# A change to a kernel

A Trainium2 kernel in Tile for eight cores. Each change is traced through the code before it is run; then its result is given, and at the end why.

## The inputs

From the reference program:

~~~python
kernel_name = 'mk_recurrent_d1_jaxref_r4_7fe1a6'
~~~

The reference program's inputs, by name, type and shape, before any split over the cores:

~~~text
L0_attn_u: bfloat16 [8, 1024, 256]
L0_attn_in_proj_w: bfloat16 [1156, 256]
L0_attn_conv_w: bfloat16 [640, 4]
L0_attn_conv_b: bfloat16 [640]
L0_attn_dt_bias: bfloat16 [4]
L0_attn_A_log: bfloat16 [4]
L0_attn_D: bfloat16 [4]
L0_attn_rms_w: bfloat16 [512]
L0_attn_out_w: bfloat16 [256, 512]
L0_ffn_gate_w: bfloat16 [16, 256]
L0_ffn_w_gate: bfloat16 [16, 256, 128]
L0_ffn_w_up: bfloat16 [16, 256, 128]
L0_ffn_w_down: bfloat16 [16, 128, 256]
L0_ffn_ws_gate: bfloat16 [256, 128]
L0_ffn_ws_up: bfloat16 [256, 128]
L0_ffn_ws_down: bfloat16 [128, 256]
~~~

## The kernel

This version passes the check below.

~~~python
from contextlib import ExitStack
import concourse.bass as bass
import concourse.tile as tile
from concourse import mybir
from concourse.libnrt import (
    PhysicalAddress,
    get_dma_mask_from_physical,
    logical_to_physical_core_id,
)
AF = mybir.ActivationFunctionType
OP = mybir.AluOpType
BF = mybir.dt.bfloat16
F32 = mybir.dt.float32
I32 = mybir.dt.int32
U32 = mybir.dt.uint32
AX = mybir.AxisListType
ET = mybir.EngineType
L = 1024
H = 256
NH = 4
E = 16
CUT = 5
CAPS = (128, 80)
NS = [E * n for n in CAPS]
PIECES = [(0, 2), (2, 4), (4, 6), (6, 8)]
def input_shard_spec():
    return {"L0_attn_u": (("core_a", "core_b", "hbm"), None, None)}
def kernel(tc, ins, outs):
    nc = tc.nc
    out = outs[0]
    u = ins["L0_attn_u"]
    V, S, G, T = nc.vector, nc.scalar, nc.gpsimd, nc.tensor
    order = mybir.DependencyInfo(mybir.DependencyClass.NoSync, mybir.DependencyReason.DATA)
    def after(inst, dep):
        tc.add_manual_dep(inst.ins, dep.ins.name, order, reason="engine order")
    with (
        tc.tile_pool(name="const", bufs=1) as cp,
        tc.tile_pool(name="work", bufs=2) as wp,
        tc.tile_pool(name="xp", bufs=3) as xp,
        tc.tile_pool(name="rp", bufs=1) as rp,
        tc.tile_pool(name="yp", bufs=3) as yp4,
        tc.tile_pool(name="ps", bufs=6, space=bass.MemoryType.PSUM) as pp,
        tc.tile_pool(name="pst", bufs=2, space=bass.MemoryType.PSUM) as pt,
        tc.manual_schedule(),
    ):
        def mm():
            return pp.tile([128, 512], F32, name="mm")
        def tpb():
            return pt.tile([128, 1024], BF, name="tpb")
        def shared_slot(name, n):
            return rp.tile([128, n], BF, name=name)[:]
        wi = ins["L0_attn_in_proj_w"]
        x = cp.tile([128, 8, H], BF, name="x")
        small = cp.tile([20, H], BF, name="small")
        cw = cp.tile([128, 5, 4], BF, name="cw")
        hv = cp.tile([128, 3, NH], BF, name="hv")
        winp = shared_slot("r4b", 2304).rearrange("p (e h) -> p e h", h=H)
        cbT = cp.tile([128, 5], BF, name="cbT")
        ow = cp.tile([128, 2, 512], BF, name="ow")
        rmsw = cp.tile([128, 4], BF, name="rmsw")
        W = cp.tile([128, E + 1, 3, 256], BF, name="W")
        xs = [nc.dram_tensor(f"xs{i}", [NS[i], H], BF) for i in range(2)]
        eo = [nc.dram_tensor(f"eo{i}", [NS[i], H], BF) for i in range(2)]
        Lm = cp.tile([128, 8, NH, 128], BF, name="Lm")
        zz = cp.tile([128, H], BF, name="zz")
        ones = cp.tile([128, 128], BF, name="ones")
        V.memset(ones[:], 1.0)
        V.memset(zz[:].bitcast(U32), 0)
        for c in range(0, 8, 2):
            (nc.sync, nc.scalar)[c // 2 % 2].dma_start(
                out=x[:, c : c + 2, :],
                in_=u[0, c * 128 : (c + 2) * 128, :].rearrange("(c p) h -> p c h", p=128),
            )
        nc.scalar.dma_start(out=cw[:], in_=ins["L0_attn_conv_w"][:, :].rearrange("(e p) k -> p e k", p=128))
        nc.sync.dma_start(out=small[0:16, :], in_=ins["L0_ffn_gate_w"][:, :])
        nc.sync.dma_start(out=small[16:20, :], in_=wi[1152:1156, :])
        nc.sync.dma_start(out=winp[:, 4:9, :], in_=wi[512:1152, :].rearrange("(e p) h -> p e h", p=128))
        for i, nm in enumerate(("dt_bias", "A_log")):
            nc.sync.dma_start(out=hv[:, i, :], in_=ins["L0_attn_" + nm][:].partition_broadcast(128))
        nc.sync.dma_start(out=winp[:, 0:4, :], in_=wi[0:512, :].rearrange("(e p) h -> p e h", p=128))
        for i in range(2):
            nc.sync.dma_start(out=xs[i][:, :].rearrange("(p b) h -> p b h", p=128), in_=zz[:, None, :].broadcast_to([128, NS[i] // 128, H]))
        nc.sync.dma_start(out=hv[:, 2, :], in_=ins["L0_attn_D"][:].partition_broadcast(128))
        nc.sync.dma_start(out=cbT[:], in_=ins["L0_attn_conv_b"][:].rearrange("(e p) -> p e", p=128))
        for i, sh in enumerate(("gate", "up")):
            nc.sync.dma_start(out=W[:, E, i], in_=ins["L0_ffn_ws_" + sh][:, :].rearrange("(p k) m -> p (k m)", k=2))
            nc.sync.dma_start(out=W[:, 0:E, i], in_=ins["L0_ffn_w_" + sh][:].rearrange("e (p k) m -> p e (k m)", k=2))
        nc.sync.dma_start(out=rmsw[:], in_=ins["L0_attn_rms_w"][:].rearrange("(c p) -> p c", p=128))
        nc.sync.dma_start(out=ow[:], in_=ins["L0_attn_out_w"][:, :].rearrange("(o p) c -> p o c", p=128))
        ident = cp.tile([128, 128], BF, name="ident")
        tri = cp.tile([128, 128], BF, name="tri")
        ustr = cp.tile([128, 128], BF, name="ustr")
        slt = cp.tile([128, 128], BF, name="slt")
        zb = cp.tile([128, 128], BF, name="zb")
        hm = cp.tile([128, 8], F32, name="hm")
        eps5 = cp.tile([128, 1], F32, name="eps5")
        V.memset(eps5[:], 1e-5)
        V.memset(zb[:], 0.0)
        LT = cp.tile([128, 4, 128], BF, name="LT")
        rhsL = cp.tile([128, 2, 8, 128], BF, name="rhsL")
        Csp = cp.tile([128, 4, 2, 4, 8], BF, name="Csp")
        pj = shared_slot("pj", 5 * (L + 3)).rearrange("p (e i) -> p e i", e=5)
        CT0 = cp.tile([128, L], BF, name="CT0")
        BwZ, Ss = [], []
        for i in range(2):
            BwZ.append(cp.tile([128, NH, 128], BF, name=f"BwZ{i}"))
        for i in range(7):
            Ss.append(cp.tile([128, NH, 128], BF, name=f"S{i}"))
        V.memset(Csp[:], 0.0)
        V.memset(LT[0:32], 1.0)
        V.memset(pj[:, :, 0:3], 0.0)
        V.memset(hm[:], -0.5)
        capc = cp.tile([1, 2], F32, name="capc")
        for i in range(2):
            V.memset(capc[:, i : i + 1], CAPS[i] + 0.5)
        V.memset(CT0[64:128, :], 0.0)
        for i in range(2):
            V.memset(BwZ[i][:, :, 0:64], 0.0)
        ioe = cp.tile([128, E], F32, name="ioe")
        off1 = cp.tile([128, 8, E], F32, name="off1")
        base1 = cp.tile([1, 8, E], BF, name="base1")
        G.affine_select(out=ident[:], in_=ones[:], pattern=[[-1, 128]], compare_op=OP.is_equal, fill=0.0, base=0, channel_multiplier=1)
        G.affine_select(out=slt[:], in_=ones[:], pattern=[[1, 128]], compare_op=OP.is_gt, fill=0.0, base=0, channel_multiplier=-1)
        G.iota(ioe[:], pattern=[[1, E]], base=0, channel_multiplier=0, allow_small_or_imprecise_dtypes=True)
        for n, cs in zip(CAPS, (slice(0, CUT), slice(CUT, 8))):
            G.iota(off1[:, cs], pattern=[[0, cs.stop - cs.start], [n, E]], base=n, channel_multiplier=0, allow_small_or_imprecise_dtypes=True)
            G.iota(base1[:, cs], pattern=[[0, cs.stop - cs.start], [n, E]], base=0, channel_multiplier=0, allow_small_or_imprecise_dtypes=True)
        G.affine_select(out=tri[:], in_=ones[:], pattern=[[1, 128]], compare_op=OP.is_ge, fill=0.0, base=0, channel_multiplier=-1)
        G.affine_select(out=ustr[:], in_=ones[:], pattern=[[-1, 128]], compare_op=OP.is_gt, fill=0.0, base=0, channel_multiplier=1)
        sel3 = cp.tile([64, 3, 8], F32, name="sel3")
        for r in (0, 32):
            G.affine_select(out=sel3[r : r + 32], in_=ones[r : r + 32, 0:24].rearrange("p (k a) -> p k a", k=3), pattern=[[-8, 3], [-1, 8]], compare_op=OP.is_equal, fill=0.0, base=0, channel_multiplier=1)
        sel = cp.tile([64, 8], BF, name="sel")
        G.tensor_tensor(out=sel3[:, 0], in0=sel3[:, 0], in1=sel3[:, 1], op=OP.add)
        G.tensor_tensor(out=sel[:], in0=sel3[:, 0], in1=sel3[:, 2], op=OP.add)
        selb = cp.tile([64, 8, 128], BF, name="selb")
        G.tensor_copy(out=selb[:], in_=sel[:, :, None].broadcast_to([64, 8, 128]))
        mA = cp.tile([64, 128], BF, name="mA")
        mB = cp.tile([64, 128], BF, name="mB")
        A2 = cp.tile([64, 128], BF, name="A2")
        G.affine_select(out=A2[:], in_=ones[0:64, :], pattern=[[1, 128]], compare_op=OP.is_ge, fill=0.0, base=0, channel_multiplier=-2)
        G.affine_select(out=mA[:], in_=A2[:], pattern=[[-1, 128]], compare_op=OP.is_ge, fill=0.0, base=1, channel_multiplier=2)
        G.affine_select(out=mB[:], in_=zb[0:64, :], pattern=[[1, 128]], compare_op=OP.is_ge, fill=-32768.0, base=0, channel_multiplier=-2)
        G.tensor_copy(out=LT[64:128], in_=mA[:, None, :].broadcast_to([64, 4, 128]))
        for i in range(2):
            G.tensor_copy(out=rhsL[64:128, i], in_=mB[:, None, :].broadcast_to([64, 8, 128]))
        dg = cp.tile([128, 20, 128], BF, name="dg")
        DI = cp.tile([128, NH, 128], BF, name="DI")
        st = cp.tile([128, 8, 6], F32, name="st")
        mv = cp.tile([128, 8, 2], F32, name="mv")
        rstd = cp.tile([128, 8], F32, name="rstd")
        nmean = cp.tile([128, 8], F32, name="nmean")
        xT = shared_slot("r4", 2048).rearrange("p (a b) -> p a b", a=2)
        xn = shared_slot("r4c", 2048).rearrange("p (c h) -> p c h", h=H)
        xnT = cp.tile([128, 2, L], BF, name="xnT")
        WT = cp.tile([128, 2, 1152], BF, name="WT")
        gdT = cp.tile([128, 2, 20], BF, name="gdT")
        for c in range(9):
            if c < 8:
                V.bn_stats(out=st[:, c, :], in_=x[:, c, :])
            if c > 0:
                V.bn_aggr(out=mv[:, c - 1, :], in_=st[:, c - 1, :])
        V.tensor_scalar(out=nmean[:], in0=mv[:, :, 0], scalar1=-1.0, scalar2=None, op0=OP.mult)
        S.activation(rstd[:, 0:1], eps5[:], AF.Sqrt)
        def transpose_tokens(src, dst, q, copy):
            ps = tpb()
            for hh in range(2):
                for c in range(4):
                    T.transpose(ps[:, (hh * 4 + c) * 128 : (hh * 4 + c + 1) * 128], src[:, q * 4 + c, hh::2], ident[:])
            copy(out=dst[:, :, q * 512 : (q + 1) * 512], in_=ps[:].rearrange("p (a b) -> p a b", a=2))
        transpose_tokens(x, xT, 0, S.copy)
        ps = tpb()
        for hh in range(2):
            T.transpose(ps[:, hh * 20 : hh * 20 + 20], small[:, hh::2], ident[0:20, 0:20])
        S.copy(out=gdT[:], in_=ps[:, 0:40].rearrange("p (a b) -> p a b", a=2))
        S.activation(rstd[:], mv[:, :, 1], AF.Sqrt, bias=eps5[:])
        transpose_tokens(x, xT, 1, S.copy)
        V.reciprocal(out=rstd[:], in_=rstd[:])
        for c in (0, 5, 1, 6, 2, 7, 3, 4):
            (V if c < 5 else G).tensor_scalar(out=xn[:, c, :], in0=x[:, c, :], scalar1=nmean[:, c : c + 1], scalar2=rstd[:, c : c + 1], op0=OP.add, op1=OP.mult)
        def weights(e0, ne, copy):
            ps = tpb()
            for hh in range(2):
                for e in range(ne):
                    T.transpose(ps[:, (hh * ne + e) * 128 : (hh * ne + e + 1) * 128], winp[:, e0 + e, hh::2], ident[:])
            copy(out=WT[:, :, e0 * 128 : (e0 + ne) * 128], in_=ps[:, 0 : 256 * ne].rearrange("p (a b) -> p a b", a=2))
        G.affine_select(out=dg[:], in_=cw[:].rearrange("p e k -> p (e k)")[:, :, None].broadcast_to([128, 20, 128]), pattern=[[0, 20], [-1, 128]], compare_op=OP.is_equal, fill=0.0, base=0, channel_multiplier=1)
        G.affine_select(out=DI[:], in_=hv[:, 2, :, None].broadcast_to([128, NH, 128]), pattern=[[0, NH], [-1, 128]], compare_op=OP.is_equal, fill=0.0, base=0, channel_multiplier=1)
        weights(7, 2, S.copy)
        sgps = mm()
        for hh in range(2):
            T.matmul(sgps[:, 0:16], lhsT=ones[:], rhs=gdT[:, hh, 0:16], start=(hh == 0), stop=(hh == 1))
        lps = mm()
        for c in range(8):
            for hh in range(2):
                T.matmul(lps[:, c * E : (c + 1) * E], lhsT=xT[:, hh, c * 128 : (c + 1) * 128], rhs=gdT[:, hh, 0:16], start=(hh == 0), stop=(hh == 1))
        lg = cp.tile([128, 8, E], F32, name="lg")
        V.tensor_tensor(out=lg[:], in0=sgps[:, None, 0:16].broadcast_to([128, 8, E]), in1=nmean[:, :, None].broadcast_to([128, 8, E]), op=OP.mult)
        V.tensor_tensor(out=lg[:], in0=lg[:], in1=lps[:, 0:128].rearrange("p (c e) -> p c e", c=8), op=OP.add)
        mx = cp.tile([128, 8, 8], F32, name="mx")
        ix = cp.tile([128, 8, 8], U32, name="ix")
        for c in range(8):
            V.max(out=mx[:, c, :], in_=lg[:, c, :])
        for c in range(8):
            V.max_index(out=ix[:, c, :], in_max=mx[:, c, :], in_values=lg[:, c, :])
        ixf = cp.tile([128, 8, 2], F32, name="ixf")
        V.tensor_copy(out=ixf[:], in_=ix[:, :, 0:2])
        oh = cp.tile([128, 2, 8, E], BF, name="oh")
        for k in range(2):
            V.tensor_tensor(out=oh[:, k], in0=ioe[:, None, :].broadcast_to([128, 8, E]), in1=ixf[:, :, k : k + 1].broadcast_to([128, 8, E]), op=OP.is_equal)
        ohf = cp.tile([128, 2, 8, E], F32, name="ohf")
        msk = cp.tile([128, 8, E], BF, name="msk")
        V.tensor_tensor(out=msk[:], in0=oh[:, 0], in1=oh[:, 1], op=OP.add)
        transpose_tokens(xn, xnT, 0, S.copy)
        transpose_tokens(xn, xnT, 1, S.copy)
        weights(4, 3, S.copy)
        dps = mm()
        for c in range(8):
            for hh in range(2):
                T.matmul(dps[:, c * NH : (c + 1) * NH], lhsT=xnT[:, hh, c * 128 : (c + 1) * 128], rhs=gdT[:, hh, 16:20], start=(hh == 0), stop=(hh == 1))
        dtr = cp.tile([128, 8, NH], F32, name="dtr")
        V.tensor_tensor(out=dtr[:], in0=dps[:, 0:32].rearrange("p (c h) -> p c h", c=8), in1=hv[:, None, 0, :].broadcast_to([128, 8, NH]), op=OP.add)
        sg = cp.tile([128, 8, 2], F32, name="sg")
        V.tensor_tensor(out=sg[:], in0=mx[:, :, 0:2], in1=rstd[:, :, None].broadcast_to([128, 8, 2]), op=OP.mult)
        V.tensor_scalar(out=sg[:], in0=sg[:], scalar1=-87.0, scalar2=None, op0=OP.max)
        def in_proj(e, q, copy):
            ps = mm()
            for hh in range(2):
                T.matmul(ps[:], lhsT=WT[:, hh, 512 + e * 128 : 640 + e * 128], rhs=xnT[:, hh, q * 512 : (q + 1) * 512], start=(hh == 0), stop=(hh == 1))
            copy(out=pj[:, e, 3 + q * 512 : 3 + (q + 1) * 512], in_=ps[:])
        rps = mm()
        nps = mm()
        def rank_matmuls():
            T.matmul(rps[:, 0:128], lhsT=slt[:], rhs=msk[:].rearrange("p c e -> p (c e)"), start=True, stop=False, skip_group_check=True)
            T.matmul(rps[:, 0:128], lhsT=ones[0:1, :], rhs=base1[:].rearrange("p c e -> p (c e)"), start=False, stop=False, skip_group_check=True)
            for c in range(7):
                end = CUT if c < CUT else 8
                if c + 1 < end:
                    T.matmul(rps[:, (c + 1) * E : end * E].rearrange("p (c e) -> p c e", e=E), lhsT=ones[:], rhs=msk[:, c, None, :].broadcast_to([128, end - 1 - c, E]), start=False, stop=(c == 6), skip_group_check=True)
            for q, cs in enumerate((range(CUT), range(CUT, 8))):
                for c in cs:
                    T.matmul(nps[:, q * E : (q + 1) * E], lhsT=ones[:], rhs=msk[:, c, :], start=(c == cs[0]), stop=(c == cs[-1]))
        rank_matmuls()
        S.activation(dtr[:], dtr[:], AF.Softplus)
        ea = cp.tile([128, NH], F32, name="ea")
        S.activation(ea[:], hv[:, 1, :], AF.Exp)
        S.activation(sg[:], sg[:], AF.Exp, scale=-1.0)
        in_proj(4, 0, S.copy)
        rk = cp.tile([128, 8, E], F32, name="rk")
        rkp = rps[:, 0:128].rearrange("p (c e) -> p c e", c=8)
        V.tensor_tensor(out=rk[:], in0=rkp, in1=off1[:], op=OP.is_ge)
        V.scalar_tensor_tensor(out=rk[:], in0=rk[:], scalar=8192.0, in1=rkp, op0=OP.mult, op1=OP.add)
        rk2 = cp.tile([128, 2, 8, E], F32, name="rk2")
        V.tensor_tensor(out=rk2[:], in0=oh[:], in1=rk[:, None].broadcast_to([128, 2, 8, E]), op=OP.mult)
        posf = cp.tile([128, 2, 8], F32, name="posf")
        V.reduce_sum(out=posf[:], in_=rk2[:], axis=AX.X)
        pos = cp.tile([128, 2, 8], I32, name="pos")
        V.tensor_copy(out=pos[:], in_=posf[:])
        for i in range(2):
            V.tensor_scalar(out=rhsL[32:64, i], in0=selb[32:64], scalar1=-1.0, scalar2=None, op0=OP.mult)
        dta = cp.tile([128, 8, NH], F32, name="dta")
        V.tensor_tensor(out=dta[:], in0=dtr[:], in1=ea[:, None, :].broadcast_to([128, 8, NH]), op=OP.mult)
        V.tensor_scalar(out=dta[:], in0=dta[:], scalar1=-1.0, scalar2=-87.0, op0=OP.mult, op1=OP.max)
        dap = cp.tile([128, 2, 32], BF, name="dap")
        V.tensor_copy(out=dap[:, 0], in_=dta[:].rearrange("p c h -> p (c h)"))
        V.tensor_tensor(out=dap[:, 1], in0=dta[:].rearrange("p c h -> p (c h)"), in1=dap[:, 0], op=OP.subtract)
        for c in range(8):
            for k in range(2):
                i = G.indirect_dma_start(out=xs[int(c >= CUT)][:, :], out_offset=bass.IndirectOffsetOnAxis(ap=pos[:, k, c : c + 1], axis=0), in_=xn[:, c, :], in_offset=None, oob_is_err=False)
                if c not in (0, CUT) or k > 0:
                    tc.declare_no_dep(i.ins, group=f"sc{int(c >= CUT)}", reason="distinct rows")
                tc.add_to_no_dep_group(f"sc{int(c >= CUT)}", i.ins)
        in_proj(4, 1, S.copy)
        in_proj(0, 0, S.copy)
        cps = mm()
        for i, w in ((2, tri), (0, ustr), (1, ones)):
            for part in range(2):
                T.matmul(cps[:, i * 32 : (i + 1) * 32], lhsT=w[:], rhs=dap[:, part], start=(part == 0), stop=(part == 1))
        cum = cps[:, 64:96].rearrange("p (q a) -> p q a", q=4)
        r1 = cp.tile([128, 4, 8], F32, name="r1")
        V.tensor_copy(out=Csp[:, :, :, 0, :], in_=cum[:, :, None, :].broadcast_to([128, 4, 2, 8]))
        V.tensor_tensor(out=r1[:], in0=cum, in1=Csp[:, :, 0, 0, :], op=OP.subtract)
        V.tensor_copy(out=Csp[:, :, :, 1, :], in_=r1[:, :, None, :].broadcast_to([128, 4, 2, 8]))
        V.tensor_tensor(out=Csp[:, :, :, 2, :], in0=r1[:, :, None, :].broadcast_to([128, 4, 2, 8]), in1=Csp[:, :, :, 1, :], op=OP.subtract)
        V.tensor_copy(out=ohf[:], in_=oh[:])
        top = cp.tile([1, 2], F32, name="top")
        V.reduce_max(out=top[:], in_=nps[0:1, 0 : 2 * E].rearrange("p (q e) -> p q e", q=2), axis=AX.X)
        V.tensor_tensor(out=top[:], in0=top[:], in1=capc[:], op=OP.is_gt)
        over = cp.tile([1, 1], I32, name="over")
        V.reduce_max(out=over[:], in_=top[:], axis=AX.X)
        posg = cp.tile([128, 2, 8], I32, name="posg")
        V.tensor_copy(out=posg[:], in_=pos[:])
        in_proj(1, 0, S.copy)
        dec = cp.tile([128, 2, 8, NH], F32, name="dec")
        ec16 = cp.tile([128, 32], BF, name="ec16")
        S.activation(ec16[:], cps[:, 64:96], AF.Exp)
        S.activation(dec[:].rearrange("p a c h -> p (a c h)"), cps[:, 0:64], AF.Exp)
        wz = []
        weights(0, 4, lambda out, in_: wz.append((out, in_)))
        in_proj(2, 0, S.copy)
        ps = tpb()
        T.transpose(ps[0:32, 512:640], ec16[:], ident[:])
        for q in range(4):
            T.transpose(ps[0:64, q * 128 : (q + 1) * 128], Csp[:, q].rearrange("p d k a -> p (d k a)"), ident[:])
        segT = cp.tile([32, 512], BF, name="segT")
        V.tensor_copy(out=segT[:], in_=ps[0:32, 0:512])
        S.copy(out=LT[32:64].rearrange("p q i -> p (q i)"), in_=ps[32:64, 0:512])
        def seg_mask(q, a=0, b=8):
            V.tensor_tensor(out=rhsL[0:32, q % 2, a:b], in0=selb[0:32, a:b], in1=segT[:, None, q * 128 : (q + 1) * 128].broadcast_to([32, b - a, 128]), op=OP.mult)
        seg_mask(0, 0, 4)
        seg_mask(0, 4, 8)
        seg_mask(1)
        ecT = cp.tile([32, 128], BF, name="ecT")
        S.copy(out=ecT[:], in_=ps[0:32, 512:640])
        ecd = nc.dram_tensor("ecd", [32, 128], BF)
        nc.sync.dma_start(out=ecd[:, :], in_=ecT[:])
        nc.sync.dma_start(out=W[:, E, 2], in_=ins["L0_ffn_ws_down"][:, :])
        nc.sync.dma_start(out=W[:, 0:E, 2], in_=ins["L0_ffn_w_down"][:].rearrange("e p h -> p e h"))
        ecb = cp.tile([128, 8, NH, 128], BF, name="ecb")
        in_proj(3, 0, S.copy)
        for c in range(8):
            ps = mm()
            T.matmul(ps[:], lhsT=LT[:, c // 2, :], rhs=rhsL[:, c // 2 % 2, (c % 2) * 4 : (c % 2) * 4 + 4, :].rearrange("p a i -> p (a i)"), start=True, stop=True)
            S.activation(Lm[:, c].rearrange("p h i -> p (h i)"), ps[:], AF.Exp)
            if c in (1, 3):
                seg_mask(c // 2 + 2)
            if c % 2:
                in_proj(c // 2, 1, V.tensor_copy)
        NG = 8
        xbs, xts, ams = {}, {}, {}
        def ex_load(g):
            n = CAPS[g // 4]
            xbs[g] = xp.tile([128, 4, H], BF, name="xb")
            r = g % 4 * 4 * n
            nc.sync.dma_start(out=xbs[g][0:n], in_=xs[g // 4][r : r + 4 * n, :].rearrange("(b p) h -> p b h", p=n))
        for g in range(3):
            ex_load(g)
        nc.sync.dma_start(out=ecb[:].rearrange("p c h i -> p (c h i)"), in_=ecd[:, :].flatten().partition_broadcast(128))
        ye = cp.tile([128, 4096], BF, name="ye")[:].rearrange("p (c k h) -> p c k h", c=8, k=2)
        Wf = W[:].rearrange("p e w m -> p (e w m)")
        some = nc.values_load(over[0:1, 0:1], min_val=0, max_val=1, skip_runtime_bounds_check_because="a comparison")
        with tc.If(some > 0):
            V.memset(ye[:], 0.0)
            with tc.For_i(0, E) as e:
                for q in range(2):
                    gu = (mm(), mm())
                    for w in range(2):
                        for hh in range(2):
                            T.matmul(gu[w][:], lhsT=Wf[:, bass.ds(e * 768 + (w * 256 + hh * 128), 128)], rhs=xnT[:, hh, q * 512 : (q + 1) * 512], start=(hh == 0), stop=(hh == 1))
                    a = wp.tile([128, 512], BF, name="a")
                    S.activation(a[:], gu[0][:], AF.Silu)
                    V.tensor_tensor(out=a[:], in0=a[:], in1=gu[1][:], op=OP.mult)
                    for c in range(q * 4, q * 4 + 4):
                        o = mm()
                        T.matmul(o[:, 0:H], lhsT=a[:, c % 4 * 128 : (c % 4 + 1) * 128], rhs=Wf[:, bass.ds(e * 768 + 512, 256)], start=True, stop=True)
                        for k in range(2):
                            V.scalar_tensor_tensor(out=ye[:, c, k, :], in0=o[:, 0:H], scalar=ohf[:, k, c, bass.ds(e, 1)], in1=ye[:, c, k, :], op0=OP.mult, op1=OP.add)
            V.memset(posg[:], 16384)
        V.tensor_scalar(out=sg[:], in0=sg[:], scalar1=1.0, scalar2=None, op0=OP.add)
        V.reciprocal(out=sg[:], in_=sg[:])
        ssum = cp.tile([128, 8], F32, name="ssum")
        V.tensor_tensor(out=ssum[:], in0=sg[:, :, 0], in1=sg[:, :, 1], op=OP.add)
        V.tensor_scalar(out=ssum[:], in0=ssum[:], scalar1=1e-20, scalar2=None, op0=OP.add)
        V.reciprocal(out=ssum[:], in_=ssum[:])
        rw = cp.tile([128, 8, 2], F32, name="rw")
        V.tensor_tensor(out=rw[:], in0=sg[:], in1=ssum[:, :, None].broadcast_to([128, 8, 2]), op=OP.mult)
        V.tensor_scalar(out=rw[:], in0=rw[:], scalar1=2.5, scalar2=None, op0=OP.mult)
        xc = cp.tile([128, 5, L], BF, name="xc")
        ash = cp.tile([128, L], BF, name="ash")
        def conv(e, q):
            ps = mm()
            for k in range(4):
                T.matmul(ps[:], lhsT=dg[:, e * 4 + k, :], rhs=pj[:, e, q * 512 + k : q * 512 + k + 512], start=(k == 0), stop=(k == 3))
            S.activation(xc[:, e, q * 512 : (q + 1) * 512], ps[:], AF.Silu, bias=cbT[:, e : e + 1])
        def zproj(h, q):
            sl = slice(q * 512, (q + 1) * 512)
            ps = mm()
            for hh in range(2):
                T.matmul(ps[:], lhsT=WT[:, hh, h * 128 : (h + 1) * 128], rhs=xnT[:, hh, sl], start=(hh == 0), stop=(hh == 1))
            S.activation(zy[0][:, h, sl], ps[:], AF.Tanh, scale=0.5)
        def shared(q):
            sl = slice(q * 512, (q + 1) * 512)
            gu = (mm(), mm())
            for w in range(2):
                for hh in range(2):
                    T.matmul(gu[w][:], lhsT=W[:, E, w, hh * 128 : (hh + 1) * 128], rhs=xnT[:, hh, sl], start=(hh == 0), stop=(hh == 1))
            a = wp.tile([128, 512], BF, name="a")
            S.activation(a[:], gu[0][:], AF.Silu)
            V.tensor_tensor(out=ash[:, sl], in0=a[:], in1=gu[1][:], op=OP.mult)
        XB = cp.tile([128, 8, 5, 128], BF, name="XB")
        rr = cp.tile([128, 8], F32, name="rr")
        owT = cp.tile([128, 4, H], BF, name="owT")
        CBs = cp.tile([128, 8, 128], BF, name="CBs")
        def cb_stage(q):
            ps = mm()
            for c in range(4):
                sl = slice((q * 4 + c) * 128, (q * 4 + c + 1) * 128)
                T.matmul(ps[:, c * 128 : (c + 1) * 128], lhsT=xc[:, 4, sl], rhs=CT0[:, sl], start=True, stop=True)
            V.tensor_tensor(out=CBs[:, q * 4 : q * 4 + 4, :], in0=ps[:].rearrange("p (c i) -> p c i", c=4), in1=tri[:, None, :].broadcast_to([128, 4, 128]), op=OP.mult)
        def mix_m(c, eng):
            eng.tensor_tensor(out=Lm[:, c], in0=Lm[:, c], in1=CBs[:, c, None, :].broadcast_to([128, NH, 128]), op=OP.mult)
        def mix(c):
            sl = slice(c * 128, (c + 1) * 128)
            G.tensor_tensor(out=Lm[:, c], in0=Lm[:, c], in1=DI[:], op=OP.add)
            if c > 0:
                G.tensor_tensor(out=ecb[:, c], in0=ecb[:, c], in1=xc[:, 4, None, sl].broadcast_to([128, NH, 128]), op=OP.mult)
        def state_a(c):
            sl = slice(c * 128, (c + 1) * 128)
            ps = tpb()
            for e in (4, 0, 1, 2, 3):
                T.transpose(ps[:, e * 128 : (e + 1) * 128], xc[:, e, sl], ident[:])
            S.copy(out=XB[:, c].rearrange("p a b -> p (a b)"), in_=ps[:, 0:640])
            if c < 7:
                V.tensor_tensor(out=BwZ[c % 2][:, :, 64:128], in0=XB[:, c, 4, None, 0:64].broadcast_to([128, NH, 64]), in1=dec[:, 0, c, :, None].broadcast_to([128, NH, 64]), op=OP.mult)
        def state_b(c):
            if c < 7:
                sp = mm()
                for h in range(NH):
                    T.matmul(sp[:, h * 128 : (h + 1) * 128], lhsT=BwZ[c % 2][:, h, :], rhs=XB[:, c, h, :], start=True, stop=True)
                if c == 0:
                    V.tensor_copy(out=Ss[c][:].rearrange("p a b -> p (a b)"), in_=sp[:])
                else:
                    for h in range(NH):
                        V.scalar_tensor_tensor(out=Ss[c][:, h, :], in0=Ss[c - 1][:, h, :], scalar=dec[:, 1, c, h : h + 1], in1=sp[:, h * 128 : (h + 1) * 128], op0=OP.mult, op1=OP.add)
        def output_y(c, mid=None):
            yp = mm()
            for h in range(NH):
                o = yp[:, h * 128 : (h + 1) * 128]
                T.matmul(o, lhsT=XB[:, c, h, :], rhs=Lm[:, c, h, :], start=True, stop=(c == 0))
                if c > 0:
                    T.matmul(o, lhsT=Ss[c - 1][:, h, :], rhs=ecb[:, c, h, :], start=False, stop=True)
            yg = yp4.tile([128, NH, 128], BF, name="yg")
            y2 = yp4.tile([128, NH, 128], BF, name="y2")
            if c >= 4:
                S.activation(y2[:].rearrange("p h i -> p (h i)"), yp[:], AF.Square)
            if mid is not None:
                mid(y2)
            V.scalar_tensor_tensor(out=yg[:], in0=zy[0][:, :, c * 128 : (c + 1) * 128], scalar=1.0, in1=yp[:].rearrange("p (h i) -> p h i", h=NH), op0=OP.add, op1=OP.mult)
            if c < 4:
                S.activation(y2[:].rearrange("p h i -> p (h i)"), yp[:], AF.Square)
            return yg, y2
        def squares(a, b, ps, k, y2s):
            for c in range(a, b):
                for h in range(NH):
                    T.matmul(ps[:, k + c - a : k + c - a + 1], lhsT=y2s[c - a][:, h, :], rhs=ones[:, 0:1], start=(h == 0), stop=(h == 3))
        def mean(a, b, ps, k):
            V.tensor_scalar(out=rr[:, a:b], in0=ps[:, k : k + b - a], scalar1=4.0 / 512, scalar2=4e-5, op0=OP.mult, op1=OP.add)
        def output_s(c, yg, y2):
            so = mm()
            if c < 4:
                squares(c, c + 1, so, H, [y2])
            for h in range(NH):
                T.matmul(so[:, 0:H], lhsT=yg[:, h, :], rhs=owT[:, h, :], start=(h == 0), stop=(h == 3))
            if c < 4:
                mean(c, c + 1, so, H)
            S.copy(out=s_all[:, c, :], in_=so[:, 0:H])
        def rms(a, b):
            G.tensor_tensor(out=rr[:, a:b], in0=rr[:, a:b], in1=hm[:, a:b], op=OP.pow)
        def ex_transpose(g):
            n = CAPS[g // 4]
            tp = tpb()
            for hh in range(2):
                for b in range(4):
                    T.transpose(tp[:, (hh * 4 + b) * n : (hh * 4 + b + 1) * n], xbs[g][0:n, b, hh::2], ident[0:n, 0:n])
            xts[g] = wp.tile([128, 1024], BF, name="xt")
            V.tensor_copy(out=xts[g][:, 0 : 8 * n], in_=tp[:, 0 : 8 * n])
        def ex_up(g):
            n = CAPS[g // 4]
            gu = (mm(), mm())
            for w in range(2):
                for j in range(4):
                    for hh in range(2):
                        T.matmul(gu[w][:, j * n : (j + 1) * n], lhsT=W[:, g % 4 * 4 + j, w, hh * 128 : (hh + 1) * 128], rhs=xts[g][:, (hh * 4 + j) * n : (hh * 4 + j + 1) * n], start=(hh == 0), stop=(hh == 1))
            a = wp.tile([128, 512], BF, name="a")
            S.activation(a[:, 0 : 4 * n], gu[0][:, 0 : 4 * n], AF.Silu)
            ams[g] = wp.tile([128, 512], BF, name="am")
            V.tensor_tensor(out=ams[g][:, 0 : 4 * n], in0=a[:, 0 : 4 * n], in1=gu[1][:, 0 : 4 * n], op=OP.mult)
        def ex_down(g, queue=None):
            n = CAPS[g // 4]
            eob = wp.tile([128, 4, H], BF, name="eob")
            for b in range(2):
                o = mm()
                for j in range(2):
                    jj = b * 2 + j
                    T.matmul(o[0:n, j * H : (j + 1) * H], lhsT=ams[g][:, jj * n : (jj + 1) * n], rhs=W[:, g % 4 * 4 + jj, 2, :], start=True, stop=True)
                (V.tensor_copy if g == 7 and b == 1 else S.copy)(out=eob[0:n, 2 * b : 2 * b + 2, :].rearrange("p a b -> p (a b)"), in_=o[0:n, :])
            r = g % 4 * 4 * n
            (queue or nc.sync).dma_start(out=eo[g // 4][r : r + 4 * n, :].rearrange("(b p) h -> p b h", p=n), in_=eob[0:n])
        zy = []
        dw = shared_slot("r4b", 2304)[:, 0:2048].rearrange("p (a i) -> p a i", i=128)
        s_all = shared_slot("r4c", 2048).rearrange("p (c h) -> p c h", h=H)
        mineall = shared_slot("r4", 2048).rearrange("p (c h) -> p c h", h=H)
        everys = [cp.tile([128, 7, (b - a) * H], BF, name=f"every{i}") for i, (a, b) in enumerate(PIECES)]
        def out_weights():
            ps = tpb()
            for ct in range(4):
                for o in range(2):
                    T.transpose(ps[:, (ct * 2 + o) * 128 : (ct * 2 + o + 1) * 128], ow[:, o, ct * 128 : (ct + 1) * 128], ident[:])
            V.tensor_tensor(out=owT[:], in0=ps[:].rearrange("p (a b) -> p a b", a=4), in1=rmsw[:, :, None].broadcast_to([128, 4, H]), op=OP.mult)
        def gather(c):
            for k in range(2):
                G.indirect_dma_start(out=ye[:, c, k, :], out_offset=None, in_=eo[int(c >= CUT)][:, :], in_offset=bass.IndirectOffsetOnAxis(ap=posg[:, k, c : c + 1], axis=0), oob_is_err=False)
        def combine(c):
            f = mm()
            T.matmul(f[:, 0:H], lhsT=ash[:, c * 128 : (c + 1) * 128], rhs=W[:, E, 2, :], start=True, stop=False)
            T.matmul(f[:, 0:H], lhsT=dw[:, 2 * c, :], rhs=ye[:, c, 0, :], start=False, stop=False)
            T.matmul(f[:, 0:H], lhsT=dw[:, 2 * c + 1, :], rhs=ye[:, c, 1, :], start=False, stop=True)
            gg = wp.tile([128, H], BF, name=f"gg{c % 2}")
            S.activation(gg[:], f[:, 0:H], AF.Silu)
            V.scalar_tensor_tensor(out=gg[:], in0=gg[:], scalar=rr[:, c : c + 1], in1=s_all[:, c, :], op0=OP.mult, op1=OP.mult)
            V.tensor_tensor(out=mineall[:, c, :], in0=gg[:], in1=x[:, c, :], op=OP.add)
        def send(i):
            a, b = PIECES[i]
            every = everys[i]
            mine = mineall[:, a:b, :]
            for arm in tc.SwitchCoreId([ET.Pool, ET.SP], n=128):
                lg0 = arm.logical
                base = lg0 - lg0 % 8
                phys = [logical_to_physical_core_id(base + r, arm.node_id_4, trn_type="TRN2") for r in range(8)]
                masks = [get_dma_mask_from_physical(phys[r], phys[0]) for r in range(8)]
                if lg0 % 8 == 0:
                    if i == 0:
                        cc.wait_entry_barrier(synchronizes=[p[:] for p in everys])
                    cc.wait_inc(cc.sems[i], sum(bin(m).count("1") for m in masks[1:]), acquire=[every[:]])
                    nc.sync.dma_start(out=out[0, a * 128 : b * 128, :].rearrange("(c p) h -> p c h", p=128), in_=mine)
                    for c in range(a, b):
                        nc.sync.dma_start(out=out[1:8, c * 128 : (c + 1) * 128, :].rearrange("r p h -> p r h"), in_=every[:, :, (c - a) * H : (c - a + 1) * H])
                else:
                    pa = PhysicalAddress.from_phys(phys[0])
                    cc.remote_dma(every[:, lg0 % 8 - 1, :], mine.rearrange("p c h -> p (c h)"), remote_sem=cc.sems[i], pid=pa.pnc, routing_id=pa.rid, dma_engine_mask=masks[lg0 % 8])
        G.affine_select(out=dw, in_=rw[:].rearrange("p c k -> p (c k)")[:, :, None].broadcast_to([128, 16, 128]), pattern=[[0, 16], [-1, 128]], compare_op=OP.is_equal, fill=0.0, base=0, channel_multiplier=1)
        for q in range(2):
            conv(4, q)
            V.tensor_copy(out=CT0[0:64, q * 512 : (q + 1) * 512], in_=xc[64:128, 4, q * 512 : (q + 1) * 512])
        S.copy(out=wz[0][0][:, 0], in_=wz[0][1][:, 0])
        conv(0, 0)
        S.copy(out=wz[0][0][:, 1], in_=wz[0][1][:, 1])
        shared(0)
        conv(1, 0)
        ex_transpose(0)
        conv(2, 0)
        cb_stage(0)
        conv(3, 0)
        ex_transpose(1)
        ex_up(0)
        cb_stage(1)
        for c in range(4):
            mix_m(c, G)
            mix(c)
        state_a(0)
        mix_m(4, V)
        mix(4)
        cc = None
        yy = {}
        def ys(c):
            if c < 8:
                yy[c] = output_y(c)
            if c > 0:
                output_s(c - 1, *yy.pop(c - 1))
        def new_z():
            zy.append(shared_slot("pj", 5 * (L + 3))[:, 0 : NH * L].rearrange("p (h i) -> p h i", h=NH))
        fill = {
            0: [lambda: conv(0, 1), lambda: conv(1, 1)],
            1: [lambda: conv(2, 1), lambda: conv(3, 1)],
            2: [lambda: (new_z(), zproj(0, 0)), lambda: zproj(1, 0)],
            3: [out_weights, lambda: (zproj(2, 0), zproj(3, 0))],
            4: [lambda: ys(0), lambda: zproj(0, 1)],
            5: [lambda: ys(1), lambda: zproj(1, 1), lambda: ys(2), lambda: zproj(2, 1)],
            6: [lambda: ys(3), lambda: output_s(3, *yy.pop(3))],
        }
        stack = ExitStack()
        with stack:
            for g in range(NG):
                if g + 1 < NG:
                    ex_up(g + 1)
                if g + 3 < NG:
                    ex_load(g + 3)
                if g < 7:
                    state_a(g + 1)
                ex_down(g)
                fill[g][0]()
                if g + 2 < NG:
                    ex_transpose(g + 2)
                if g == 6:
                    zproj(3, 1)
                    ex_down(7, nc.scalar)
                    fill[g][1]()
                    state_b(g)
                    combine(0)
                    combine(1)
                    break
                state_b(g)
                for f in fill[g][1:]:
                    f()
                if g in (0, 1, 2):
                    mix_m(g + 5, V)
                    mix(g + 5)
                if g == 3:
                    cc = stack.enter_context(tc.collective(replica_groups=[list(range(8))], shared_outs=[p[:] for p in everys], sems=len(PIECES)))
                    for c in range(CUT):
                        gather(c)
                if g == 5:
                    rms(0, 2)
            rms(2, 4)
            yy[4] = output_y(4)
            gather(5)
            send(0)
            yy[5] = output_y(5)
            sq = mm()
            squares(4, 6, sq, 0, [yy[4][1], yy[5][1]])
            mean(4, 6, sq, 0)
            rms(4, 6)
            gather(6)
            combine(2)
            combine(3)
            send(1)
            shared(1)
            yy[6] = output_y(6)
            output_s(4, *yy[4])
            output_s(5, *yy[5])
            combine(4)
            combine(5)
            gather(7)
            send(2)
            def mid(y2):
                sq = mm()
                squares(6, 8, sq, 0, [yy[6][1], y2])
                mean(6, 8, sq, 0)
            yy[7] = output_y(7, mid)
            rms(6, 8)
            output_s(6, *yy[6])
            output_s(7, *yy[7])
            combine(6)
            combine(7)
            send(3)
~~~

## The check

Each version is built for the chip and then run in the instruction-level simulator with its race detector on. The run must end, and the outputs must be finite and agree with the reference within bounds. A version can fail by a data race, a semaphore race, a deadlock, NaN or inf, wrong values, a read of memory that it has not written, or a refusal by the build. The simulator fills memory that was never written with NaN and refuses most reads of bytes that still belong to an earlier tile. Tile gives a tile its slot at its first write; tiles of one tag take their slots in the order in which the code first writes them, while other ready work may be reordered; a deadlock over slots is found when the kernel is built.

## Change 1, to the kernel above

~~~diff
--- before.py
+++ after.py
@@ -308,34 +308,8 @@
         def seg_mask(q, a=0, b=8):
             V.tensor_tensor(out=rhsL[0:32, q % 2, a:b], in0=selb[0:32, a:b], in1=segT[:, None, q * 128 : (q + 1) * 128].broadcast_to([32, b - a, 128]), op=OP.mult)
         seg_mask(0, 0, 4)
-        seg_mask(0, 4, 8)
-        seg_mask(1)
-        ecT = cp.tile([32, 128], BF, name="ecT")
-        S.copy(out=ecT[:], in_=ps[0:32, 512:640])
-        ecd = nc.dram_tensor("ecd", [32, 128], BF)
-        nc.sync.dma_start(out=ecd[:, :], in_=ecT[:])
         nc.sync.dma_start(out=W[:, E, 2], in_=ins["L0_ffn_ws_down"][:, :])
         nc.sync.dma_start(out=W[:, 0:E, 2], in_=ins["L0_ffn_w_down"][:].rearrange("e p h -> p e h"))
-        ecb = cp.tile([128, 8, NH, 128], BF, name="ecb")
-        in_proj(3, 0, S.copy)
-        for c in range(8):
-            ps = mm()
-            T.matmul(ps[:], lhsT=LT[:, c // 2, :], rhs=rhsL[:, c // 2 % 2, (c % 2) * 4 : (c % 2) * 4 + 4, :].rearrange("p a i -> p (a i)"), start=True, stop=True)
-            S.activation(Lm[:, c].rearrange("p h i -> p (h i)"), ps[:], AF.Exp)
-            if c in (1, 3):
-                seg_mask(c // 2 + 2)
-            if c % 2:
-                in_proj(c // 2, 1, V.tensor_copy)
-        NG = 8
-        xbs, xts, ams = {}, {}, {}
-        def ex_load(g):
-            n = CAPS[g // 4]
-            xbs[g] = xp.tile([128, 4, H], BF, name="xb")
-            r = g % 4 * 4 * n
-            nc.sync.dma_start(out=xbs[g][0:n], in_=xs[g // 4][r : r + 4 * n, :].rearrange("(b p) h -> p b h", p=n))
-        for g in range(3):
-            ex_load(g)
-        nc.sync.dma_start(out=ecb[:].rearrange("p c h i -> p (c h i)"), in_=ecd[:, :].flatten().partition_broadcast(128))
         ye = cp.tile([128, 4096], BF, name="ye")[:].rearrange("p (c k h) -> p c k h", c=8, k=2)
         Wf = W[:].rearrange("p e w m -> p (e w m)")
         some = nc.values_load(over[0:1, 0:1], min_val=0, max_val=1, skip_runtime_bounds_check_because="a comparison")
@@ -356,6 +330,34 @@
                         for k in range(2):
                             V.scalar_tensor_tensor(out=ye[:, c, k, :], in0=o[:, 0:H], scalar=ohf[:, k, c, bass.ds(e, 1)], in1=ye[:, c, k, :], op0=OP.mult, op1=OP.add)
             V.memset(posg[:], 16384)
+            S.activation(capc[:], capc[:], AF.Exp, scale=0.0)
+        seg_mask(0, 4, 8)
+        seg_mask(1)
+        ecT = cp.tile([32, 128], BF, name="ecT")
+        S.copy(out=ecT[:], in_=ps[0:32, 512:640])
+        ecd = nc.dram_tensor("ecd", [32, 128], BF)
+        nc.sync.dma_start(out=ecd[:, :], in_=ecT[:])
+        ecb = cp.tile([128, 8, NH, 128], BF, name="ecb")
+        for c in range(8):
+            ps = mm()
+            T.matmul(ps[:], lhsT=LT[:, c // 2, :], rhs=rhsL[:, c // 2 % 2, (c % 2) * 4 : (c % 2) * 4 + 4, :].rearrange("p a i -> p (a i)"), start=True, stop=True)
+            S.activation(Lm[:, c].rearrange("p h i -> p (h i)"), ps[:], AF.Exp)
+            if c == 1:
+                in_proj(3, 0, S.copy)
+            if c in (1, 3):
+                seg_mask(c // 2 + 2)
+            if c % 2:
+                in_proj(c // 2, 1, V.tensor_copy)
+        NG = 8
+        xbs, xts, ams = {}, {}, {}
+        def ex_load(g):
+            n = CAPS[g // 4]
+            xbs[g] = xp.tile([128, 4, H], BF, name="xb")
+            r = g % 4 * 4 * n
+            nc.sync.dma_start(out=xbs[g][0:n], in_=xs[g // 4][r : r + 4 * n, :].rearrange("(b p) h -> p b h", p=n))
+        for g in range(3):
+            ex_load(g)
+        nc.sync.dma_start(out=ecb[:].rearrange("p c h i -> p (c h i)"), in_=ecd[:, :].flatten().partition_broadcast(128))
         V.tensor_scalar(out=sg[:], in0=sg[:], scalar1=1.0, scalar2=None, op0=OP.add)
         V.reciprocal(out=sg[:], in_=sg[:])
         ssum = cp.tile([128, 8], F32, name="ssum")
~~~

### Trace

1. The diff, in order.
 - Hunk 1 takes out, after `seg_mask(0, 0, 4)`: the other two `seg_mask` calls, `ecT`, `ecd`, `ecb`, `in_proj(3, 0, S.copy)`, the eight-trip `Lm` loop (tag `mm`), `ex_load` with three loads (tag `xb`), and the `ecb` broadcast load. The two `W[..., 2]` loads stay and now precede `values_load` directly.
 - Hunk 2 adds `S.activation(capc[:], capc[:], AF.Exp, scale=0.0)` inside the `If`, then puts the removed lines back after it. `in_proj(3, 0, S.copy)` now sits in trip c = 1.

2. Does the moved `S.copy(out=ecT[:], in_=ps[0:32, 512:640])` still name the right tile? The outer `ps` was bound by `ps = tpb()` ahead of the `ec16` transpose. The `If` body binds `gu`, `a`, `o`, `e`, `q`, `w`, `hh`, `c`, `k`, never `ps`; `seg_mask` binds nothing; `in_proj` has its own local. `ps = mm()` comes later, inside the `Lm` loop. The bytes at columns 512:640 are those of `T.transpose(ps[0:32, 512:640], ec16[:], ident[:])`.

3. Can the `tpb` pool run out over the `If`? It has two slots. The tile captured in `wz` holds one until the two `S.copy(out=wz[0][0]...` lines; the outer `ps` holds the other until the `ecT` copy. The `If` takes no `tpb`. The next one is `ex_transpose(0)`, after both `wz` copies and the `ecT` copy, so both slots have been released by instructions that wait for nothing later.

4. Can the six `mm` slots jam? Before the `If`, the last `mm` tiles are `cps`, read by V and by the two Exp activations, and `in_proj(1, 0)` and `in_proj(2, 0)`, copied by S. `nps` is read by `reduce_max` before `over`. All those readers precede the `If`. One loop trip writes 2 × (2 + 4) = 12 tiles; each `gu` and `o` is consumed in the same half. Afterwards, trip c = 0 takes one tile; c = 1 takes its own, then `in_proj(3, 0)`, then `in_proj(0, 1)`, each evacuated in program order; c = 7 takes its own and `in_proj(3, 1)`. No tile waits on a later one.

5. Are `rhsL` halves rewritten early? `seg_mask(0, 0, 4)` writes half 0, a 0:4, before the `If`; the rest of half 0 and half 1 follow after it. Trip 0 reads half 0 a 0:4, trip 1 a 4:8, then `seg_mask(2)` rewrites half 0. Trips 2 and 3 read half 1, then `seg_mask(3)` rewrites it; trips 4 to 7 read the new halves. Tile adds the WAR waits. The body does not touch `rhsL`, `segT` or `LT`.

6. Does the body miss data that the moved lines used to supply? It reads `xnT`, `Wf`, `ohf`, `ye` and `posg`. `W` thirds 0 and 1 are loaded early and third 2 just above. `ohf`, `posg` and `over` are written before it. None depends on `Lm`, `ecb` or `xb`.

7. Is the new activation legal? `capc` is a [1, 2] F32 SBUF tile, both columns written by `V.memset`; the in-place ScalarE operand is fp32 SBUF. scale 0.0 gives exp(0) = 1, finite. The only other reader, `op=OP.is_gt` on `top`, comes earlier and Tile orders the WAR; nothing reads `capc` later. Its neighbour is the body's Silu; the Trainium skill says the compiler back end places the load for a table set.

8. Does `ex_load` still see the scattered rows? The scatters into `xs` may now be in flight across the `If`, where formerly the loads were issued first. Reader and writers name the same `xs` tensors and the scatters are all traced before the loads, so each load takes RAW waits on the group; the group only removes edges between scatters. `posg` is a separate tile, so `V.memset(posg[:], 16384)` does not disturb `pos` under a running scatter. The back edge of this default `For_i` drains before its reset.

9. `ecd` is written from `ecT` and read by the `ecb` load. Both are on `nc.sync`, whose order alone gives no landed data, as the Trainium skill warns for DMAs; the shared DRAM tensor gives Tile the semaphore edge. `pj[:, 3, 3:515]` is written in trip 1, ahead of `conv(3, 0)`, and halo columns 0:3 by the early memset.

10. Weighing: the body is independent of what moved, names resolve to the same tiles, and slots free themselves. The riskiest access is the `xs` read across the branch, closed by `in_=xs[g // 4][r : r + 4 * n, :]` naming the scattered tensor. The forecast is a pass.

Verdict before the run: it passes the check (chance of passing: 87 in 100).

### Result

The version passed the check.

## Why change 1 passed

A near version deadlocked:

~~~text
concourse.bass_interp.DeadlockException: Deadlock detected!
Tile mm_563 (needed by I-549, BassTileConditionalBlock from kernel.py::318) is waiting for a slot of tag 'mm' (without tag= or offset=, a tile's tag is its name) of pool 'ps' (bufs=6); only 1 of that tag's slots is held (by mm_538), but this control-flow block can't start until as many are free as its body uses.
If the tiles on a line above must be live at the same time, raise bufs= for their tag or give some of them another tag.
Core 0, ins I-615, InstTensorTensor from kernel.py::309 deadlocked waiting for instruction I-549, BassTileConditionalBlock from kernel.py::318 to start in instruction I-615
[cut]
~~~

From that version to this one:

~~~diff
--- before.py
+++ after.py
@@ -311,6 +311,4 @@
         nc.sync.dma_start(out=W[:, E, 2], in_=ins["L0_ffn_ws_down"][:, :])
         nc.sync.dma_start(out=W[:, 0:E, 2], in_=ins["L0_ffn_w_down"][:].rearrange("e p h -> p e h"))
-        held = []
-        in_proj(3, 0, lambda out, in_: held.append((out, in_)))
         ye = cp.tile([128, 4096], BF, name="ye")[:].rearrange("p (c k h) -> p c k h", c=8, k=2)
         Wf = W[:].rearrange("p e w m -> p (e w m)")
@@ -341,9 +339,10 @@
         nc.sync.dma_start(out=ecd[:, :], in_=ecT[:])
         ecb = cp.tile([128, 8, NH, 128], BF, name="ecb")
-        S.copy(out=held[0][0], in_=held[0][1])
         for c in range(8):
             ps = mm()
             T.matmul(ps[:], lhsT=LT[:, c // 2, :], rhs=rhsL[:, c // 2 % 2, (c % 2) * 4 : (c % 2) * 4 + 4, :].rearrange("p a i -> p (a i)"), start=True, stop=True)
             S.activation(Lm[:, c].rearrange("p h i -> p (h i)"), ps[:], AF.Exp)
+            if c == 1:
+                in_proj(3, 0, S.copy)
             if c in (1, 3):
                 seg_mask(c // 2 + 2)
~~~

The likeliest break was a PSUM tile of tag `mm` left live across the `If`. The near version did that: `in_proj(3, 0, lambda out, in_: held.append((out, in_)))` wrote its matmuls before the block, while `S.copy(out=held[0][0], in_=held[0][1])` came after it.

The message supplies the rule: the block "can't start until as many are free as its body uses". One slot, mm_538, likely the held tile, was enough to stop it. The body writes 2 × (2 + 4) = 12 `mm` tiles a trip against `bufs=6`, so it reuses the slots and needs all six free at its start. The held tile's reader lay after the block, and I-615, a tensor_tensor, was itself waiting for that block I-549 to start. The build gave no program.

Here the lines `if c == 1:` / `in_proj(3, 0, S.copy)` put write and evacuation together after the branch. Every `mm` tile made earlier is read before it, among them `cps` by the Exp activations and V, `nps` by `V.reduce_max(out=top[:]...`, and `in_proj(1, 0)` and `in_proj(2, 0)` by `S.copy`. Two `tpb` tiles do cross the branch, the one in `wz` and the outer `ps`, but the body uses no `tpb`.

On a chip. No chip run of this version is shown, and a pass in the simulator leaves that open.

The trace in hindsight. Step 4 decided it: "All those readers precede the `If`" is what leaves the `mm` slots free when the block must start. It did not state the block-wide rule, which comes from the message, and step 10 named the `xs` read as the riskiest instead. Step 6 is false where it says the body "reads `xnT`, `Wf`, `ohf`, `ye` and `posg`": `posg` is only written there, by `V.memset(posg[:], 16384)`. The counts hold on recount: 12 `mm` tiles a trip, two `tpb` slots held, columns 3:515. The pass settles, in the simulator, the doubts over `ecd`, `xs` and the moved `ps` read.

To carry over. When work moves across a Tile `If`, list each tile written before it that still has a read or write after it and that the block's body does not use, and check that its tag still leaves as many free slots as the block's body uses.
